# Splitting the transposed-probability evacuation between ScalarE and VectorE, with per-engine completion semaphores and a reordered step on both engines

A Trainium2 kernel in raw Bass, reviewed for correctness before it was run.

## The reference

~~~python
import numpy as np
import jax
import jax.numpy as jnp
def _softmax(x, axis=-1):
    return jax.nn.softmax(x, axis=axis)
def _gelu(x):
    return jax.nn.gelu(x, approximate=True)
def _silu(x):
    return jax.nn.silu(x)
def _sigmoid(x):
    return jax.nn.sigmoid(x)
def _layernorm(x, axis=-1, eps=1e-05):
    m = jnp.mean(x, axis=axis, keepdims=True)
    v = jnp.var(x, axis=axis, keepdims=True)
    return (x - m) / jnp.sqrt(v + eps)
def _scatter_add(tgt, idx, src, axis=0):
    return tgt.at[idx].add(src)
def _segment_sum(src, seg, n):
    return jax.ops.segment_sum(src, seg, n)
kernel_name = 'mk_seq_postln_d1_jaxref_r8_f4a712'
def setup_inputs(seed: int=0):
    np.random.seed(seed)
    _w = jnp.asarray
    def _L0_attn_setup():
        import jax, jax.numpy as jnp
        import numpy as np
        B, T, DM = (2, 256, 128)
        DH = 128
        NH = DM // DH
        ROTARY_BASE = 10000.0
        def fractional_rope(x, base):
            dh = x.shape[-1]
            rot, skip = jnp.split(x, 2, axis=-1)
            width = rot.shape[-1]
            half = width // 2
            t = rot.shape[-2]
            positions = jnp.arange(t)[:, None]
            dims = jnp.arange(half)
            ang_freqs = jnp.power(base, -dims / half)[None, :]
            radians = positions * ang_freqs
            cos = jnp.cos(radians).astype(x.dtype)
            sin = jnp.sin(radians).astype(x.dtype)
            even, odd = jnp.split(rot, 2, axis=-1)
            r_even = even * cos - odd * sin
            r_odd = even * sin + odd * cos
            return jnp.concatenate([r_even, r_odd, skip], axis=-1)
        key = jax.random.key(seed)
        ks = jax.random.split(key, 5)
        scale = (1.0 / DM) ** 0.5
        x = jax.random.normal(ks[0], (B, T, DM), dtype=jnp.float32)
        wq = jax.random.normal(ks[1], (NH, DM, DH), dtype=jnp.float32) * scale
        wk = jax.random.normal(ks[2], (NH, DM, DH), dtype=jnp.float32) * scale
        wv = jax.random.normal(ks[3], (NH, DM, DH), dtype=jnp.float32) * scale
        wo = jax.random.normal(ks[4], (NH * DH, DM), dtype=jnp.float32) * (1.0 / (NH * DH)) ** 0.5
        return {'x': x, 'wq': wq, 'wk': wk, 'wv': wv, 'wo': wo}
    _L0_attn_in = _L0_attn_setup()
    def _L0_ffn_setup():
        import jax, jax.numpy as jnp
        import numpy as np
        def _binarize(w):
            alpha = jax.lax.stop_gradient(jnp.mean(jnp.abs(w), axis=1, keepdims=True))
            bw = alpha * jnp.sign(w)
            return w + jax.lax.stop_gradient(bw - w)
        key = jax.random.key(seed)
        k1, k2, k3, k4, k5 = jax.random.split(key, 5)
        D, H = (128, 512)
        x = jax.random.normal(k1, (64, 196, D), dtype=jnp.float32)
        w1 = jax.random.normal(k2, (H, D), dtype=jnp.float32) * 0.02
        b1 = jax.random.normal(k3, (H,), dtype=jnp.float32) * 0.02
        w2 = jax.random.normal(k4, (D, H), dtype=jnp.float32) * 0.02
        b2 = jax.random.normal(k5, (D,), dtype=jnp.float32) * 0.02
        return {'x': x, 'w1': w1, 'b1': b1, 'w2': w2, 'b2': b2}
    _L0_ffn_in = _L0_ffn_setup()
    _d = {'L0_attn_x': _L0_attn_in['x'], 'L0_attn_wq': _L0_attn_in['wq'], 'L0_attn_wk': _L0_attn_in['wk'], 'L0_attn_wv': _L0_attn_in['wv'], 'L0_attn_wo': _L0_attn_in['wo'], 'L0_ffn_w1': _L0_ffn_in['w1'], 'L0_ffn_b1': _L0_ffn_in['b1'], 'L0_ffn_w2': _L0_ffn_in['w2'], 'L0_ffn_b2': _L0_ffn_in['b2']}
    _x0 = _d['L0_attn_x']
    _d['L0_attn_x'] = jax.random.normal(jax.random.fold_in(jax.random.key(seed), 1), (8, 1024, 128), dtype=_x0.dtype)
    del _x0
    return _d
def reference(L0_attn_x, L0_attn_wq, L0_attn_wk, L0_attn_wv, L0_attn_wo, L0_ffn_w1, L0_ffn_b1, L0_ffn_w2, L0_ffn_b2):
    def _L0_attn_ref(x, wq, wk, wv, wo):
        import jax, jax.numpy as jnp
        import numpy as np
        B, T, DM = (2, 256, 128)
        DH = 128
        NH = DM // DH
        ROTARY_BASE = 10000.0
        def fractional_rope(x, base):
            dh = x.shape[-1]
            rot, skip = jnp.split(x, 2, axis=-1)
            width = rot.shape[-1]
            half = width // 2
            t = rot.shape[-2]
            positions = jnp.arange(t)[:, None]
            dims = jnp.arange(half)
            ang_freqs = jnp.power(base, -dims / half)[None, :]
            radians = positions * ang_freqs
            cos = jnp.cos(radians).astype(x.dtype)
            sin = jnp.sin(radians).astype(x.dtype)
            even, odd = jnp.split(rot, 2, axis=-1)
            r_even = even * cos - odd * sin
            r_odd = even * sin + odd * cos
            return jnp.concatenate([r_even, r_odd, skip], axis=-1)
        b, t, dm = x.shape
        q = jnp.einsum('btd,hdk->bhtk', x, wq)
        k = jnp.einsum('btd,hdk->bhtk', x, wk)
        v = jnp.einsum('btd,hdk->bhtk', x, wv)
        q = fractional_rope(q, ROTARY_BASE)
        k = fractional_rope(k, ROTARY_BASE)
        inv_sqrt_dh = DH ** (-0.5)
        q = q * inv_sqrt_dh
        k = k * inv_sqrt_dh
        s = jnp.einsum('bhik,bhjk->bhij', q, k)
        i = jnp.arange(t)[:, None]
        j = jnp.arange(t)[None, :]
        mask = jnp.less(i, j).astype(s.dtype)
        s = s - 1e+30 * mask
        p = jax.nn.softmax(s, axis=-1)
        o = jnp.einsum('bhij,bhjv->bihv', p, v)
        o = jnp.reshape(o, (b, t, NH * DH))
        return jnp.einsum('bto,od->btd', o, wo)
    def _L0_ffn_ref(x, w1, b1, w2, b2):
        import jax, jax.numpy as jnp
        import numpy as np
        def _binarize(w):
            alpha = jax.lax.stop_gradient(jnp.mean(jnp.abs(w), axis=1, keepdims=True))
            bw = alpha * jnp.sign(w)
            return w + jax.lax.stop_gradient(bw - w)
        bw1 = _binarize(w1)
        h = jnp.einsum('bsd,hd->bsh', x, bw1) + b1
        h = jax.nn.gelu(h, approximate=False)
        bw2 = _binarize(w2)
        out = jnp.einsum('bsh,dh->bsd', h, bw2) + b2
        return out
    x = L0_attn_x
    x = _layernorm(x + _L0_attn_ref(x, L0_attn_wq, L0_attn_wk, L0_attn_wv, L0_attn_wo), axis=-1)
    x = _layernorm(x + _L0_ffn_ref(x, L0_ffn_w1, L0_ffn_b1, L0_ffn_w2, L0_ffn_b2), axis=-1)
    return x
_drawn_inputs = setup_inputs
def setup_inputs(seed=0):
    import zlib
    import numpy as np
    out = dict(_drawn_inputs(seed))
    spreads = {}
    factors = {'L0_attn_wq': 6.157, 'L0_attn_wk': 6.087, 'L0_ffn_b1': 8.0, 'L0_ffn_b2': 2.786}
    for name, (base, spread) in spreads.items():
        noise = np.random.default_rng([zlib.crc32(name.encode()), seed]).standard_normal(out[name].shape)
        drawn = base * np.exp(spread * noise) if base else spread * noise
        out[name] = jnp.asarray(drawn.astype(out[name].dtype))
    for name, factor in factors.items():
        out[name] = (out[name] * factor).astype(out[name].dtype)
    return out
~~~

## The kernel before

This version passed the check below.

~~~python
import numpy as np
import concourse.bass as bass
from concourse import mybir
from contextlib import ExitStack
F32 = mybir.dt.float32
F32R = mybir.dt.float32r
BF16 = mybir.dt.bfloat16
ALU = mybir.AluOpType
ACT = mybir.ActivationFunctionType
AX = mybir.AxisListType
LN_EPS = 1e-5
MASKED = -1e30
def attention_ffn_kernel(nc, x, wq, wk, wv, wo, w1, b1, w2, b2, cos_t, sin_t, out):
    B, T, D = x.shape
    H = w1.shape[0]
    P = 128
    NT = T // P
    NF = H // P
    BANK = 512
    TG = BANK // P
    NG = NT // TG
    ROT = D // 2
    HALF = ROT // 2
    ROW = [P * (r * (r + 1) // 2) for r in range(NT + 1)]
    KEYS = [TG * (g + 1) for g in range(NG)]
    NPT = sum(KEYS)
    LN_STEPS = 9
    MEAN, RSTD = 2, 8
    ctx = ExitStack()
    with ctx:
        def sb(name, shape, dt=F32):
            return ctx.enter_context(nc.sbuf_tensor(name, shape, dt))
        def sem(name):
            return ctx.enter_context(nc.semaphore(name))
        ident = sb("ident", [P, P])
        ident_bf = sb("ident_bf", [P, P], BF16)
        mask_bf = sb("mask_bf", [P, P], BF16)
        minus_half = sb("minus_half", [P, NT])
        halves_c = sb("halves_c", [P, 2, NT])
        inv_d_c = sb("inv_d_c", [P, NT])
        eps_c = sb("eps_c", [P, NT])
        cos_sb = sb("cos_sb", [P, NT, 2, ROT])
        sin_sb = sb("sin_sb", [P, NT, 2, ROT])
        wqk = sb("wqk", [P, 2 * D])
        wqk_hi = sb("wqk_hi", [P, 2 * D], F32R)
        wqk_lo = sb("wqk_lo", [P, 2 * D], F32R)
        wv_sb = sb("wv_sb", [P, D])
        wvT = sb("wvT", [P, D])
        wo_sb = sb("wo_sb", [P, D])
        wvo = sb("wvo", [P, D])
        w1_sb = sb("w1_sb", [P, NF, D])
        w2_sb = sb("w2_sb", [P, H])
        neg1 = sb("neg1", [P, NF, D])
        neg2 = sb("neg2", [P, H])
        sgn1 = sb("sgn1", [P, NF, D])
        sgn2 = sb("sgn2", [P, H])
        sgn1T = sb("sgn1T", [P, NF, P], F32R)
        sgn2T = sb("sgn2T", [P, NF, D], F32R)
        sum1 = sb("sum1", [P, NF])
        sum2 = sb("sum2", [P, 1])
        alpha1 = sb("alpha1", [P, NF])
        alpha2 = sb("alpha2", [P, 1])
        b1_sb = sb("b1_sb", [P, NF])
        b2_sb = sb("b2_sb", [P, 1])
        xq = sb("xq", [P, NT, D])
        xT_hi = sb("xT_hi", [P, T], F32R)
        xT_lo = sb("xT_lo", [P, T], F32R)
        rot_cos = sb("rot_cos", [P, NT * 2, ROT])
        rot_sin = sb("rot_sin", [P, NT * 2, ROT])
        qk_tok = sb("qk_tok", [P, NT * 2, D])
        qkT_hi = sb("qkT_hi", [P, 2, T], F32R)
        qkT_lo = sb("qkT_lo", [P, 2, T], F32R)
        xa = sb("xa", [P, NT, D])
        negmax = sb("negmax", [P, NT])
        rowsum = sb("rowsum", [P, NT])
        rinv = sb("rinv", [P, NT])
        prob = sb("prob", [P, ROW[NT]])
        probT = [sb(f"probT{g}", [P, KEYS[g], BANK]) for g in range(NG)]
        pxT = sb("pxT", [P, NG, BANK])
        res1 = sb("res1", [P, NT, D])
        stat1 = sb("stat1", [P, NT, 6])
        ln1 = sb("ln1", [P, LN_STEPS, NT])
        x1 = sb("x1", [P, NT, D])
        x1T_hi = sb("x1T_hi", [P, T], F32R)
        x1T_lo = sb("x1T_lo", [P, T], F32R)
        hid = sb("hid", [P, NF, T])
        hid_hi = sb("hid_hi", [P, NF, T], F32R)
        hid_lo = sb("hid_lo", [P, NF, T], F32R)
        yT = sb("yT", [P, T])
        res2 = sb("res2", [P, NT, D])
        stat2 = sb("stat2", [P, NT, 6])
        ln2 = sb("ln2", [P, LN_STEPS, NT])
        y_out = sb("y_out", [P, NT, D])
        wide = [ctx.enter_context(nc.psum_tensor(f"wide{i}", [P, 2 * BANK], F32)) for i in range(2)]
        turn = [ctx.enter_context(nc.psum_tensor(f"turn{i}", [P, BANK], F32)) for i in range(2)]
        acc = [ctx.enter_context(nc.psum_tensor(f"acc{i}", [P, BANK], F32)) for i in range(2)]
        s_wqk_in, s_w_in = sem("s_wqk_in"), sem("s_w_in")
        s_xq_in, s_xa_in, s_stored = sem("s_xq_in"), sem("s_xa_in"), sem("s_stored")
        s_const, s_prep, s_prep_pe, s_prep_dve, s_weights = (
            sem("s_const"), sem("s_prep"), sem("s_prep_pe"), sem("s_prep_dve"), sem("s_weights"))
        s_xT, s_qk, s_qkT = sem("s_xT"), sem("s_qk"), sem("s_qkT")
        s_score, s_probT, s_px, s_proj = sem("s_score"), sem("s_probT"), sem("s_px"), sem("s_proj")
        s_x1T, s_up, s_down, s_yT = sem("s_x1T"), sem("s_up"), sem("s_down"), sem("s_yT")
        s_xT_hi, s_skip, s_qkT_hi = sem("s_xT_hi"), sem("s_skip"), sem("s_qkT_hi")
        s_exp, s_probT_out, s_px_out = sem("s_exp"), sem("s_probT_out"), sem("s_px_out")
        s_x1T_hi, s_gelu, s_y_out = sem("s_x1T_hi"), sem("s_gelu"), sem("s_y_out")
        s_xT_lo, s_rot_mul, s_qkT_lo = sem("s_xT_lo"), sem("s_rot_mul"), sem("s_qkT_lo")
        s_max, s_rinv, s_res1, s_stat1, s_x1 = sem("s_max"), sem("s_rinv"), sem("s_res1"), sem("s_stat1"), sem("s_x1")
        s_x1T_lo, s_hid_hi, s_res2, s_stat2, s_y = sem("s_x1T_lo"), sem("s_hid_hi"), sem("s_res2"), sem("s_stat2"), sem("s_y")
        s_rot_add, s_hid_lo, s_ln1, s_ln2 = sem("s_rot_add"), sem("s_hid_lo"), sem("s_ln1"), sem("s_ln2")
        def at(per, c, k):
            return per * c[0] + (per * c[1] + k)
        def run_steps(eng, step):
            for b in range(-1, 3):
                step(b)
            with eng.Fori(3, B - 1) as b:
                step(b)
            for b in range(B - 1, B + 3):
                step(b)
        def stages(b):
            if not isinstance(b, int):
                return True, True, True, True, True
            return -1 <= b < B - 1, 0 <= b < B, 1 <= b <= B, 2 <= b <= B + 1, 3 <= b <= B + 2
        block = ctx.enter_context(nc.Block())
        @block.sync
        def _(sp):
            sp.dma_start(xq[:, :, :], x[0].rearrange("(n p) d -> p n d", p=P)).then_inc(s_xq_in, 16)
            sp.dma_start(wqk[:, 0:D], wq[0]).then_inc(s_wqk_in, 16)
            sp.dma_start(wqk[:, D:2 * D], wk[0]).then_inc(s_wqk_in, 16)
            for j in range(2):
                sp.dma_start(cos_sb[:, :, j, :], cos_t.rearrange("(n p) d -> p n d", p=P)).then_inc(s_w_in, 16)
                sp.dma_start(sin_sb[:, :, j, :], sin_t.rearrange("(n p) d -> p n d", p=P)).then_inc(s_w_in, 16)
            sp.dma_start(wv_sb[:, :], wv[0]).then_inc(s_w_in, 16)
            sp.dma_start(wo_sb[:, :], wo).then_inc(s_w_in, 16)
            sp.dma_start(w1_sb[:, :, :], w1.rearrange("(p f) d -> p f d", f=NF)).then_inc(s_w_in, 16)
            sp.dma_start(w2_sb[:, :], w2).then_inc(s_w_in, 16)
            sp.dma_start(b1_sb[:, :], b1.rearrange("(p f) -> p f", f=NF)).then_inc(s_w_in, 16)
            sp.dma_start(b2_sb[:, :], b2.rearrange("(p a) -> p a", a=1)).then_inc(s_w_in, 16)
            def step(b):
                has_q, has_a, _, _, has_z = stages(b)
                if has_q and has_a:
                    sp.wait_ge(s_xT, at(NG, (b, 0), NG))
                    sp.dma_start(xq[:, :, :], x[b + 1].rearrange("(n p) d -> p n d", p=P)).then_inc(s_xq_in, 16)
                if has_a:
                    if not (isinstance(b, int) and b == 0):
                        sp.wait_ge(s_res1, at(NT, (b, 0), 0))
                    sp.dma_start(xa[:, :, :], x[b].rearrange("(n p) d -> p n d", p=P)).then_inc(s_xa_in, 16)
                if has_z:
                    sp.wait_ge(s_y, at(1, (b, -3), 1))
                    sp.dma_start(out[b - 3].rearrange("(n p) d -> p n d", p=P), y_out[:, :, :]).then_inc(s_stored, 16)
            run_steps(sp, step)
            sp.wait_ge(s_stored, 16 * B)
        @block.gpsimd
        def _(pool):
            pool.memset(ident[:, :], 0.0).then_inc(s_const, 1)
            pool.memset(ident_bf[:, :], 0.0).then_inc(s_const, 1)
            pool.memset(mask_bf[:, :], 0.0).then_inc(s_const, 1)
            for c, value in ((minus_half[:, :], -0.5), (halves_c[:, :, :], 0.5), (inv_d_c[:, :], 1.0 / D),
                             (eps_c[:, :], LN_EPS)):
                pool.memset(c, value).then_inc(s_const, 1)
            pool.wait_ge(s_const, 7)
            for m in (ident, ident_bf):
                pool.affine_select(out=m[:, :], in_=m[:, :], compare_op=ALU.not_equal, fill=1.0,
                                   base=0, pattern=[[-1, P]], channel_multiplier=1).then_inc(s_const, 1)
            pool.affine_select(out=mask_bf[:, :], in_=mask_bf[:, :], compare_op=ALU.is_ge, fill=MASKED,
                               base=0, pattern=[[-1, P]], channel_multiplier=1).then_inc(s_const, 1)
            def norm_factors(stat, ln, done, c):
                def after(n):
                    pool.wait_ge(done, at(LN_STEPS, c, n))
                mean_e, m2_e, mean_o, m2_o = (stat[:, :, j] for j in (1, 2, 4, 5))
                total, diff, mean, half, m2, part, half2, var, rstd = (ln[:, j, :] for j in range(LN_STEPS))
                pool.tensor_tensor(total, mean_e, mean_o, ALU.add).then_inc(done, 1)
                pool.tensor_tensor(diff, mean_e, mean_o, ALU.subtract).then_inc(done, 1)
                pool.tensor_tensor(m2, m2_e, m2_o, ALU.add).then_inc(done, 1)
                after(2)
                pool.tensor_tensor(ln[:, 2:4, :], ln[:, 0:2, :], halves_c[:, :, :], ALU.mult).then_inc(done, 1)
                after(3)
                pool.tensor_tensor(part, m2, inv_d_c[:, :], ALU.mult).then_inc(done, 1)
                after(4)
                pool.tensor_tensor(half2, half, half, ALU.mult).then_inc(done, 1)
                after(6)
                pool.tensor_tensor(var, part, half2, ALU.add).then_inc(done, 1)
                after(7)
                pool.tensor_tensor(var, var, eps_c[:, :], ALU.add).then_inc(done, 1)
                after(8)
                pool.tensor_tensor(rstd, var, minus_half[:, :], ALU.pow).then_inc(done, 1)
            def step(b):
                has_q, has_a, has_f, has_o, has_z = stages(b)
                q, f, z = (b, 1), (b, -1), (b, -3)
                if has_z:
                    pool.wait_ge(s_stat2, at(1, z, 1))
                    norm_factors(stat2, ln2, s_ln2, z)
                if has_f:
                    pool.wait_ge(s_stat1, at(1, f, 1))
                    norm_factors(stat1, ln1, s_ln1, f)
                if has_q:
                    for h in range(NG):
                        rows = slice(2 * TG * h, 2 * TG * (h + 1))
                        pool.wait_ge(s_rot_mul, at(NG, q, h + 1))
                        pool.tensor_tensor(qk_tok[:, rows, 0:ROT], rot_cos[:, rows, :], rot_sin[:, rows, :],
                                           ALU.add).then_inc(s_rot_add, 1)
                if has_f:
                    for j in range(NF):
                        pool.wait_ge(s_hid_hi, at(NF, f, j + 1))
                        pool.tensor_tensor(hid_lo[:, j, :], hid[:, j, :], hid_hi[:, j, :].bitcast(F32),
                                           ALU.subtract).then_inc(s_hid_lo, 1)
            run_steps(pool, step)
        def slot_of_probT(g, j):
            return sum(KEYS[:g]) + j
        @block.tensor
        def _(pe):
            pe.wait_ge(s_const, 10)
            pe.wait_ge(s_w_in, 16 * 10)
            pe.transpose(acc[0][:, 0:P], wv_sb[:, :], ident[:, :]).then_inc(s_prep_pe, 1)
            pe.wait_ge(s_prep, 1)
            for f in range(NF):
                ins = pe.transpose(turn[0][:, f * P:(f + 1) * P], sgn1[:, f, :], ident[:, :])
            ins.then_inc(s_prep_pe, 1)
            pe.wait_ge(s_prep, 2)
            for f in range(NF):
                ins = pe.transpose(turn[1][:, f * P:(f + 1) * P], sgn2[:, :].rearrange("d (p f) -> d f p", f=NF)[:, f, :], ident[:, :])
            ins.then_inc(s_prep_pe, 1)
            pe.wait_ge(s_prep, 3)
            pe.matmul(acc[1][:, 0:D], wvT[:, :], wo_sb[:, :], start=True, stop=True).then_inc(s_prep_pe, 1)
            pe.wait_ge(s_weights, 1)
            def step(b):
                has_q, has_a, has_f, has_o, has_z = stages(b)
                q, a, f, o, z = (b, 1), (b, 0), (b, -1), (b, -2), (b, -3)
                def scores(r):
                    n = 1 if r < TG else 2
                    if r in (0, TG):
                        pe.wait_ge(s_qkT_hi, at(2 * NG, a, 2 * n))
                        pe.wait_ge(s_qkT_lo, at(2 * NG, a, 2 * n))
                    if r >= 2:
                        pe.wait_ge(s_exp, at(NT, a, r - 1))
                    elif has_o:
                        pe.wait_ge(s_gelu, at(NF, o, 3 + r))
                    me = slice(r * P, (r + 1) * P)
                    parts = [(qkT_hi, qkT_hi), (qkT_hi, qkT_lo), (qkT_lo, qkT_hi)]
                    for lo in range(0, (r + 1) * P, BANK):
                        hi = min(lo + BANK, (r + 1) * P)
                        diagonal = hi == (r + 1) * P
                        for n, (qp, kp) in enumerate(parts):
                            ins = pe.matmul(wide[r % 2][:, lo:hi], qp[:, 0, me], kp[:, 1, lo:hi],
                                            start=n == 0, stop=n == 2 and not diagonal)
                        if diagonal:
                            ins = pe.matmul(wide[r % 2][:, hi - P:hi], ident_bf[:, :], mask_bf[:, :],
                                            start=False, stop=True)
                    ins.then_inc(s_score, 1)
                def turn_x1(h):
                    pe.wait_ge(s_x1, at(NG, f, h + 1))
                    if has_a:
                        pe.wait_ge(s_probT_out, at(NPT, a, slot_of_probT(1, h) + 1))
                    else:
                        pe.wait_ge(s_res2, at(NG, o, h + 1))
                    for t in range(TG):
                        ins = pe.transpose(turn[h][:, t * P:(t + 1) * P], x1[:, TG * h + t, :], ident[:, :])
                    ins.then_inc(s_x1T, 1)
                def turn_prob(g, j):
                    u = slot_of_probT(g, j)
                    pe.wait_ge(s_exp, at(NT, a, TG * (g + 1)))
                    if g == 1 and j in (0, 1) and has_o:
                        pe.wait_ge(s_res2, at(NG, o, j + 1))
                    elif g == 1 and j in (0, 1):
                        pe.wait_ge(s_xT_lo, at(NG, q, j + 1))
                    elif g == 1 and j in (2, 3) and has_f:
                        pe.wait_ge(s_x1T_lo, at(NG, f, j - 1))
                    elif u >= 2:
                        pe.wait_ge(s_probT_out, at(NPT, a, u - 1))
                    for i in range(max(j, TG * g), TG * (g + 1)):
                        c = i - TG * g
                        ins = pe.transpose(turn[j % 2][:, c * P:(c + 1) * P],
                                           prob[:, ROW[i] + j * P:ROW[i] + (j + 1) * P], ident[:, :])
                    ins.then_inc(s_probT, 1)
                def weigh(g, j, c):
                    if g == 0 and j == 0:
                        pe.wait_ge(s_xa_in, at(16, c, 16))
                        if has_o:
                            pe.wait_ge(s_y_out, at(NG, o, 1))
                    pe.wait_ge(s_probT_out, at(NPT, c, slot_of_probT(g, j) + 1))
                    lo = max(j - TG * g, 0) * P
                    ins = pe.matmul(acc[g][:, lo:BANK], xa[:, j, :], probT[g][:, j, lo:BANK],
                                    start=j == 0, stop=j == KEYS[g] - 1)
                    if j == KEYS[g] - 1:
                        ins.then_inc(s_px, 1)
                def project_out(g, c):
                    pe.wait_ge(s_px_out, at(NG, c, g + 1))
                    for t in range(TG):
                        ins = pe.matmul(acc[g][:, t * D:(t + 1) * D], pxT[:, g, t * P:(t + 1) * P], wvo[:, :],
                                        start=True, stop=True)
                    ins.then_inc(s_proj, 1)
                def turn_x(h):
                    pe.wait_ge(s_xq_in, at(16, q, 16))
                    if has_a:
                        pe.wait_ge(s_probT_out, at(NPT, a, KEYS[0] - 1 + h))
                    for t in range(TG):
                        ins = pe.transpose(turn[h][:, t * P:(t + 1) * P], xq[:, TG * h + t, :], ident[:, :])
                    ins.then_inc(s_xT, 1)
                def up(j):
                    if j == 0:
                        pe.wait_ge(s_x1T_hi, at(NG, f, NG))
                        pe.wait_ge(s_x1T_lo, at(NG, f, NG))
                    if j >= 2:
                        pe.wait_ge(s_gelu, at(NF, f, j - 1))
                    elif has_q:
                        pe.wait_ge(s_rot_mul, at(NG, q, j + 1))
                        pe.wait_ge(s_skip, at(NG, q, j + 1))
                    elif has_a:
                        pe.wait_ge(s_exp, at(NT, a, NT - 1 + j))
                    else:
                        pe.wait_ge(s_gelu, at(NF, o, 3 + j))
                    for h in range(NG):
                        cols = slice(h * BANK, (h + 1) * BANK)
                        pe.matmul(wide[j % 2][:, cols], sgn1T[:, j, :], x1T_hi[:, cols], start=True, stop=False)
                        ins = pe.matmul(wide[j % 2][:, cols], sgn1T[:, j, :], x1T_lo[:, cols], start=False, stop=True)
                    ins.then_inc(s_up, 1)
                def project_qk(h):
                    pe.wait_ge(s_xT_hi, at(NG, q, h + 1))
                    pe.wait_ge(s_xT_lo, at(NG, q, h + 1))
                    if has_a:
                        pe.wait_ge(s_exp, at(NT, a, NT - 1 + h))
                    for t in range(TG):
                        me = slice((TG * h + t) * P, (TG * h + t + 1) * P)
                        cols = slice(t * 2 * D, (t + 1) * 2 * D)
                        pe.matmul(wide[h][:, cols], xT_hi[:, me], wqk_hi[:, :], start=True, stop=False)
                        pe.matmul(wide[h][:, cols], xT_hi[:, me], wqk_lo[:, :], start=False, stop=False)
                        ins = pe.matmul(wide[h][:, cols], xT_lo[:, me], wqk_hi[:, :], start=False, stop=True)
                    ins.then_inc(s_qk, 1)
                def down(h):
                    if has_f:
                        pe.wait_ge(s_res1, at(NT, f, TG * (h + 1)))
                    cols = slice(h * BANK, (h + 1) * BANK)
                    for j in range(NF):
                        pe.wait_ge(s_hid_hi, at(NF, o, j + 1))
                        pe.wait_ge(s_hid_lo, at(NF, o, j + 1))
                        pe.matmul(acc[h][:, :], sgn2T[:, j, :], hid_hi[:, j, cols], start=j == 0, stop=False)
                        ins = pe.matmul(acc[h][:, :], sgn2T[:, j, :], hid_lo[:, j, cols], start=False, stop=j == NF - 1)
                    ins.then_inc(s_down, 1)
                def turn_qk(n):
                    h = n // 2
                    pe.wait_ge(s_rot_add, at(NG, q, h + 1))
                    pe.wait_ge(s_skip, at(NG, q, h + 1))
                    if n >= 2:
                        pe.wait_ge(s_qkT_lo, at(2 * NG, q, n - 1))
                    elif has_a:
                        pe.wait_ge(s_probT_out, at(NPT, a, NPT - 1 + n))
                    for t in range(TG):
                        ins = pe.transpose(turn[n % 2][:, t * P:(t + 1) * P],
                                           qk_tok[:, 2 * (TG * h + t) + n % 2, :], ident[:, :])
                    ins.then_inc(s_qkT, 1)
                def turn_y(h):
                    pe.wait_ge(s_y_out, at(NG, o, h + 1))
                    if has_q:
                        pe.wait_ge(s_xT_lo, at(NG, q, h + 1))
                    elif has_a:
                        pe.wait_ge(s_probT_out, at(NPT, a, KEYS[0] - 1 + h))
                    for t in range(TG):
                        me = slice((TG * h + t) * P, (TG * h + t + 1) * P)
                        ins = pe.transpose(turn[h][:, t * P:(t + 1) * P], yT[:, me], ident[:, :])
                    ins.then_inc(s_yT, 1)
                if has_a:
                    scores(0)
                    scores(1)
                if has_f:
                    for j in range(3):
                        weigh(1, j, f)
                if has_a:
                    scores(2)
                if has_f:
                    weigh(1, 3, f)
                if has_a:
                    scores(3)
                if has_f:
                    weigh(1, 4, f)
                    weigh(1, 5, f)
                if has_a:
                    scores(4)
                if has_f:
                    weigh(1, 6, f)
                    weigh(1, 7, f)
                if has_a:
                    scores(5)
                    turn_prob(0, 0)
                    turn_prob(0, 1)
                if has_o:
                    down(0)
                if has_f:
                    project_out(1, f)
                if has_a:
                    scores(6)
                if has_o:
                    down(1)
                if has_a:
                    turn_prob(0, 2)
                    turn_prob(0, 3)
                    scores(7)
                if has_q:
                    turn_x(0)
                    turn_x(1)
                if has_a:
                    for j in range(4):
                        weigh(0, j, a)
                if has_o:
                    turn_y(0)
                    turn_y(1)
                if has_q:
                    project_qk(0)
                if has_a:
                    turn_prob(1, 0)
                    turn_prob(1, 1)
                    project_out(0, a)
                if has_f:
                    turn_x1(0)
                    turn_x1(1)
                if has_q:
                    project_qk(1)
                if has_a:
                    turn_prob(1, 2)
                    turn_prob(1, 3)
                if has_f:
                    up(0)
                if has_a:
                    turn_prob(1, 4)
                    turn_prob(1, 5)
                if has_f:
                    up(1)
                if has_a:
                    turn_prob(1, 6)
                    turn_prob(1, 7)
                if has_q:
                    turn_qk(0)
                    turn_qk(1)
                if has_f:
                    up(2)
                    up(3)
                if has_q:
                    turn_qk(2)
                    turn_qk(3)
            run_steps(pe, step)
        @block.scalar
        def _(act):
            def step(b):
                has_q, has_a, has_f, has_o, has_z = stages(b)
                q, a, f, o, z = (b, 1), (b, 0), (b, -1), (b, -2), (b, -3)
                def exponentials(r):
                    if r == 0 and not (isinstance(b, int) and b == 0):
                        act.wait_ge(s_rinv, at(1, a, 0))
                    act.wait_ge(s_max, at(NT, a, r + 1))
                    act.activation(prob[:, ROW[r]:ROW[r + 1]], wide[r % 2][:, 0:(r + 1) * P], ACT.Exp,
                                   bias=negmax[:, r:r + 1], accum_out=rowsum[:, r:r + 1]).then_inc(s_exp, 1)
                def probT_out(g, j):
                    act.wait_ge(s_probT, at(NPT, a, slot_of_probT(g, j) + 1))
                    lo = max(j - TG * g, 0) * P
                    act.activation(probT[g][:, j, lo:BANK], turn[j % 2][:, lo:BANK], ACT.Copy).then_inc(s_probT_out, 1)
                def high_part(dst, src, ready, per, c, k, done):
                    act.wait_ge(ready, at(per, c, k))
                    act.activation(dst, src, ACT.Copy).then_inc(done, 1)
                def gelu(j):
                    act.wait_ge(s_up, at(NF, f, j + 1))
                    act.activation(hid[:, j, :], wide[j % 2][:, :], ACT.Gelu, bias=b1_sb[:, j:j + 1],
                                   scale=alpha1[:, j:j + 1]).then_inc(s_gelu, 1)
                def px_out(g, c):
                    act.wait_ge(s_px, at(NG, c, g + 1))
                    act.activation(pxT[:, g, :], acc[g][:, :], ACT.Copy).then_inc(s_px_out, 1)
                def halves(h):
                    return slice(h * BANK, (h + 1) * BANK)
                def y_out_half(h):
                    act.wait_ge(s_down, at(NG, o, h + 1))
                    act.activation(yT[:, halves(h)], acc[h][:, :], ACT.Identity, bias=b2_sb[:, 0:1],
                                   scale=alpha2[:, 0:1]).then_inc(s_y_out, 1)
                def skipped(h):
                    act.wait_ge(s_rot_mul, at(NG, q, h + 1))
                    act.activation(qk_tok[:, 2 * TG * h:2 * TG * (h + 1), ROT:D],
                                   wide[h][:, :].rearrange("p (n d) -> p n d", d=D)[:, :, ROT:D],
                                   ACT.Copy).then_inc(s_skip, 1)
                def qkT_high(n):
                    high_part(qkT_hi[:, n % 2, halves(n // 2)], turn[n % 2][:, :], s_qkT, 2 * NG, q, n + 1, s_qkT_hi)
                if has_a:
                    for r in range(5):
                        exponentials(r)
                if has_f:
                    px_out(1, f)
                if has_a:
                    exponentials(5)
                    probT_out(0, 0)
                    probT_out(0, 1)
                if has_o:
                    y_out_half(0)
                if has_a:
                    exponentials(6)
                if has_o:
                    y_out_half(1)
                if has_a:
                    probT_out(0, 2)
                    probT_out(0, 3)
                    exponentials(7)
                if has_q:
                    for h in range(NG):
                        high_part(xT_hi[:, halves(h)], turn[h][:, :], s_xT, NG, q, h + 1, s_xT_hi)
                if has_a:
                    px_out(0, a)
                    probT_out(1, 0)
                    probT_out(1, 1)
                if has_q:
                    skipped(0)
                if has_f:
                    for h in range(NG):
                        high_part(x1T_hi[:, halves(h)], turn[h][:, :], s_x1T, NG, f, h + 1, s_x1T_hi)
                if has_a:
                    probT_out(1, 2)
                    probT_out(1, 3)
                if has_q:
                    skipped(1)
                if has_f:
                    if isinstance(b, int) and b == 1:
                        act.wait_ge(s_weights, 1)
                    gelu(0)
                if has_a:
                    probT_out(1, 4)
                    probT_out(1, 5)
                if has_f:
                    gelu(1)
                if has_a:
                    probT_out(1, 6)
                    probT_out(1, 7)
                if has_q:
                    qkT_high(0)
                    qkT_high(1)
                if has_f:
                    gelu(2)
                    gelu(3)
                if has_q:
                    qkT_high(2)
                    qkT_high(3)
            run_steps(act, step)
        @block.vector
        def _(dve):
            dve.wait_ge(s_wqk_in, 32)
            dve.tensor_scalar(wqk[:, 0:D], wqk[:, 0:D], 1.0 / D, None, ALU.mult).then_inc(s_prep_dve, 1)
            dve.wait_ge(s_prep_dve, 1)
            dve.tensor_copy(wqk_hi[:, :], wqk[:, :]).then_inc(s_prep_dve, 1)
            dve.wait_ge(s_prep_dve, 2)
            dve.tensor_tensor(wqk_lo[:, :], wqk[:, :], wqk_hi[:, :].bitcast(F32), ALU.subtract).then_inc(s_prep_dve, 1)
            dve.wait_ge(s_w_in, 16 * 10)
            dve.tensor_scalar(neg1[:, :, :], w1_sb[:, :, :], 0.0, None, ALU.is_lt).then_inc(s_prep_dve, 1)
            dve.tensor_scalar(neg2[:, :], w2_sb[:, :], 0.0, None, ALU.is_lt).then_inc(s_prep_dve, 1)
            dve.wait_ge(s_prep_dve, 5)
            dve.scalar_tensor_tensor(sgn1[:, :, :], w1_sb[:, :, :], 0.0, neg1[:, :, :], ALU.is_gt, ALU.subtract).then_inc(s_prep, 1)
            dve.scalar_tensor_tensor(sgn2[:, :], w2_sb[:, :], 0.0, neg2[:, :], ALU.is_gt, ALU.subtract).then_inc(s_prep, 1)
            dve.wait_ge(s_prep_pe, 1)
            dve.tensor_copy(wvT[:, :], acc[0][:, 0:P]).then_inc(s_prep, 1)
            dve.tensor_reduce(sum1[:, :], w1_sb[:, :, :], axis=AX.X, op=ALU.add, apply_absolute_value=True).then_inc(s_prep_dve, 1)
            dve.tensor_reduce(sum2[:, :], w2_sb[:, :], axis=AX.X, op=ALU.add, apply_absolute_value=True).then_inc(s_prep_dve, 1)
            dve.wait_ge(s_prep_dve, 7)
            dve.tensor_scalar(alpha1[:, :], sum1[:, :], 1.0 / D, None, ALU.mult)
            dve.tensor_scalar(alpha2[:, :], sum2[:, :], 1.0 / H, None, ALU.mult)
            dve.wait_ge(s_prep_pe, 2)
            dve.tensor_copy(sgn1T[:, :, :].rearrange("p f m -> p (f m)"), turn[0][:, :])
            dve.wait_ge(s_prep_pe, 3)
            dve.tensor_copy(sgn2T[:, :, :].rearrange("p f m -> p (f m)"), turn[1][:, :])
            dve.wait_ge(s_prep_pe, 4)
            dve.tensor_copy(wvo[:, :], acc[1][:, 0:D]).then_inc(s_weights, 1)
            def step(b):
                has_q, has_a, has_f, has_o, has_z = stages(b)
                q, a, f, o, z = (b, 1), (b, 0), (b, -1), (b, -2), (b, -3)
                def halves(h):
                    return slice(h * BANK, (h + 1) * BANK)
                def row_max(r):
                    dve.wait_ge(s_score, at(NT, a, r + 1))
                    dve.tensor_reduce(negmax[:, r:r + 1], wide[r % 2][:, 0:(r + 1) * P], axis=AX.X, op=ALU.max,
                                      negate=True).then_inc(s_max, 1)
                def low_part(dst, src, high, ready, per, c, k, done):
                    dve.wait_ge(ready, at(per, c, k))
                    dve.tensor_tensor(dst, src, high.bitcast(F32), ALU.subtract).then_inc(done, 1)
                def hidden_high(j, c):
                    dve.wait_ge(s_gelu, at(NF, c, j + 1))
                    dve.tensor_copy(hid_hi[:, j, :], hid[:, j, :]).then_inc(s_hid_hi, 1)
                def rotate(h):
                    rows = slice(2 * TG * h, 2 * TG * (h + 1))
                    pairs = wide[h][:, :].rearrange("p (n d) -> p n d", d=D)
                    cos_h = cos_sb[:, :, :, :].rearrange("p n j d -> p (n j) d")[:, rows, :]
                    sin_h = sin_sb[:, :, :, :].rearrange("p n j d -> p (n j) d")[:, rows, :]
                    dve.wait_ge(s_qk, at(NG, q, h + 1))
                    dve.tensor_tensor(rot_cos[:, rows, :], pairs[:, :, 0:ROT], cos_h, ALU.mult)
                    dve.tensor_tensor(rot_sin[:, rows, 0:HALF], pairs[:, :, HALF:ROT], sin_h[:, :, 0:HALF], ALU.mult)
                    dve.tensor_tensor(rot_sin[:, rows, HALF:ROT], pairs[:, :, 0:HALF], sin_h[:, :, HALF:ROT],
                                      ALU.mult).then_inc(s_rot_mul, 1)
                def residual1(g, c):
                    dve.wait_ge(s_proj, at(NG, c, g + 1))
                    dve.wait_ge(s_rinv, at(1, c, 1))
                    if g == 0 and has_f:
                        dve.wait_ge(s_x1, at(NG, f, NG))
                    for t in range(TG * g, TG * (g + 1)):
                        c = t - TG * g
                        dve.scalar_tensor_tensor(res1[:, t, :], acc[g][:, c * D:(c + 1) * D], rinv[:, t:t + 1],
                                                 xa[:, t, :], ALU.mult, ALU.add).then_inc(s_res1, 1)
                def residual2(h):
                    dve.wait_ge(s_yT, at(NG, o, h + 1))
                    if h == 0 and has_z:
                        dve.wait_ge(s_y, at(1, z, 1))
                    dve.tensor_tensor(res2[:, TG * h:TG * (h + 1), :],
                                      turn[h][:, :].rearrange("p (n d) -> p n d", d=D),
                                      x1[:, TG * h:TG * (h + 1), :], ALU.add).then_inc(s_res2, 1)
                def statistics(res, stat, ready, per, c, done):
                    dve.wait_ge(ready, at(per, c, per))
                    for t in range(NT):
                        ins = dve.bn_stats(stat[:, t, :], res[:, t, :])
                    ins.then_inc(done, 1)
                def normalize(dst, res, ln, t):
                    return dve.tensor_scalar(dst[:, t, :], res[:, t, :], ln[:, MEAN, t:t + 1],
                                             ln[:, RSTD, t:t + 1], ALU.subtract, ALU.mult)
                def qkT_low(n):
                    h, j = n // 2, n % 2
                    low_part(qkT_lo[:, j, halves(h)], turn[j][:, :], qkT_hi[:, j, halves(h)],
                             s_qkT_hi, 2 * NG, q, n + 1, s_qkT_lo)
                if has_o:
                    hidden_high(3, o)
                if has_a:
                    row_max(0)
                    row_max(1)
                if has_z:
                    statistics(res2, stat2, s_res2, NG, z, s_stat2)
                if has_a:
                    for r in range(2, 6):
                        row_max(r)
                if has_z:
                    dve.wait_ge(s_ln2, at(LN_STEPS, z, LN_STEPS))
                    if not (isinstance(b, int) and b == 3):
                        dve.wait_ge(s_stored, at(16, z, 0))
                    for t in range(NT):
                        ins = normalize(y_out, res2, ln2, t)
                    ins.then_inc(s_y, 1)
                if has_f:
                    residual1(1, f)
                if has_a:
                    row_max(6)
                if has_f:
                    statistics(res1, stat1, s_res1, NT, f, s_stat1)
                if has_a:
                    row_max(7)
                if has_q:
                    for h in range(NG):
                        low_part(xT_lo[:, halves(h)], turn[h][:, :], xT_hi[:, halves(h)], s_xT_hi, NG, q, h + 1, s_xT_lo)
                if has_o:
                    residual2(0)
                    residual2(1)
                if has_f:
                    dve.wait_ge(s_ln1, at(LN_STEPS, f, LN_STEPS))
                    if has_o:
                        dve.wait_ge(s_res2, at(NG, o, NG))
                    for h in range(NG):
                        for t in range(TG * h, TG * (h + 1)):
                            ins = normalize(x1, res1, ln1, t)
                        ins.then_inc(s_x1, 1)
                if has_a:
                    dve.wait_ge(s_exp, at(NT, a, NT))
                    if has_f:
                        dve.wait_ge(s_res1, at(NT, f, NT))
                    dve.reciprocal(rinv[:, :], rowsum[:, :]).then_inc(s_rinv, 1)
                if has_q:
                    rotate(0)
                if has_a:
                    residual1(0, a)
                if has_f:
                    for h in range(NG):
                        low_part(x1T_lo[:, halves(h)], turn[h][:, :], x1T_hi[:, halves(h)], s_x1T_hi, NG, f, h + 1, s_x1T_lo)
                if has_q:
                    rotate(1)
                if has_f:
                    hidden_high(0, f)
                    hidden_high(1, f)
                if has_q:
                    qkT_low(0)
                    qkT_low(1)
                if has_f:
                    hidden_high(2, f)
                if has_q:
                    qkT_low(2)
                    qkT_low(3)
            run_steps(dve, step)
def rotation_tables(T, D, base=10000.0):
    half = D // 4
    freqs = np.power(np.float32(base), -np.arange(half, dtype=np.float32) / np.float32(half), dtype=np.float32)
    radians = np.arange(T, dtype=np.float32)[:, None] * freqs[None, :]
    cos, sin = np.cos(radians), np.sin(radians)
    return (np.concatenate([cos, cos], axis=1).astype(np.float32),
            np.concatenate([-sin, sin], axis=1).astype(np.float32))
_INS = ['L0_attn_x', 'L0_attn_wq', 'L0_attn_wk', 'L0_attn_wv', 'L0_attn_wo',
        'L0_ffn_w1', 'L0_ffn_b1', 'L0_ffn_w2', 'L0_ffn_b2']
def kernel(**inputs):
    import concourse.bacc as _bacc
    from concourse.bass_utils import run_bass_kernel_spmd as _run
    nc = _bacc.Bacc("TRN2", target_bir_lowering=False, num_devices=1)
    given = {name: np.ascontiguousarray(inputs[name]) for name in _INS}
    given["cos"], given["sin"] = rotation_tables(given['L0_attn_x'].shape[1], given['L0_attn_x'].shape[2])
    arrays, args = {}, []
    for name, a in given.items():
        arrays[f"in_{name}_dram"] = a
        args.append(nc.dram_tensor(f"in_{name}_dram", a.shape, mybir.dt.from_np(a.dtype), kind="ExternalInput").ap())
    shape = given['L0_attn_x'].shape
    args.append(nc.dram_tensor("out_0_dram", shape, F32, kind="ExternalOutput").ap())
    attention_ffn_kernel(nc, *args)
    r = _run(nc, [arrays], core_ids=[0])
    return r.results[0]["out_0_dram"]
~~~

## The change

The change relieves ScalarE in the pipelined step by giving the last four of the twelve probability-transpose evacuations, key blocks 4 to 7 of the second query group, to VectorE. The single semaphore `s_probT_out` becomes `s_probT_act` (eight per batch) and `s_probT_dve` (four per batch), and TensorE picks the one to wait on from the slot number. Both engines' programs are also reordered: ScalarE evacuates the next batch's transposed x before the last exponential and the transposed x1 before `skipped(0)`. VectorE takes the low half of x1 before the first-group residual.

~~~diff
--- before.py
+++ after.py
@@ -23,8 +23,10 @@
     HALF = ROT // 2
     ROW = [P * (r * (r + 1) // 2) for r in range(NT + 1)]
     KEYS = [TG * (g + 1) for g in range(NG)]
     NPT = sum(KEYS)
+    ACT_PT = NPT - 4
+    DVE_PT = NPT - ACT_PT
     LN_STEPS = 9
     MEAN, RSTD = 2, 8
     ctx = ExitStack()
     with ctx:
@@ -101,12 +103,13 @@
         s_xT, s_qk, s_qkT = sem("s_xT"), sem("s_qk"), sem("s_qkT")
         s_score, s_probT, s_px, s_proj = sem("s_score"), sem("s_probT"), sem("s_px"), sem("s_proj")
         s_x1T, s_up, s_down, s_yT = sem("s_x1T"), sem("s_up"), sem("s_down"), sem("s_yT")
         s_xT_hi, s_skip, s_qkT_hi = sem("s_xT_hi"), sem("s_skip"), sem("s_qkT_hi")
-        s_exp, s_probT_out, s_px_out = sem("s_exp"), sem("s_probT_out"), sem("s_px_out")
+        s_exp, s_probT_act, s_px_out = sem("s_exp"), sem("s_probT_act"), sem("s_px_out")
         s_x1T_hi, s_gelu, s_y_out = sem("s_x1T_hi"), sem("s_gelu"), sem("s_y_out")
         s_xT_lo, s_rot_mul, s_qkT_lo = sem("s_xT_lo"), sem("s_rot_mul"), sem("s_qkT_lo")
         s_max, s_rinv, s_res1, s_stat1, s_x1 = sem("s_max"), sem("s_rinv"), sem("s_res1"), sem("s_stat1"), sem("s_x1")
+        s_probT_dve = sem("s_probT_dve")
         s_x1T_lo, s_hid_hi, s_res2, s_stat2, s_y = sem("s_x1T_lo"), sem("s_hid_hi"), sem("s_res2"), sem("s_stat2"), sem("s_y")
         s_rot_add, s_hid_lo, s_ln1, s_ln2 = sem("s_rot_add"), sem("s_hid_lo"), sem("s_ln1"), sem("s_ln2")
         def at(per, c, k):
             return per * c[0] + (per * c[1] + k)
@@ -249,14 +252,20 @@
                     ins.then_inc(s_score, 1)
                 def turn_x1(h):
                     pe.wait_ge(s_x1, at(NG, f, h + 1))
                     if has_a:
-                        pe.wait_ge(s_probT_out, at(NPT, a, slot_of_probT(1, h) + 1))
+                        wait_probT_read(1, h)
                     else:
                         pe.wait_ge(s_res2, at(NG, o, h + 1))
                     for t in range(TG):
                         ins = pe.transpose(turn[h][:, t * P:(t + 1) * P], x1[:, TG * h + t, :], ident[:, :])
                     ins.then_inc(s_x1T, 1)
+                def wait_probT_read(g, j):
+                    u = slot_of_probT(g, j)
+                    if u < ACT_PT:
+                        pe.wait_ge(s_probT_act, at(ACT_PT, a, u + 1))
+                    else:
+                        pe.wait_ge(s_probT_dve, at(DVE_PT, a, u + 1 - ACT_PT))
                 def turn_prob(g, j):
                     u = slot_of_probT(g, j)
                     pe.wait_ge(s_exp, at(NT, a, TG * (g + 1)))
                     if g == 1 and j in (0, 1) and has_o:
@@ -265,9 +274,9 @@
                         pe.wait_ge(s_xT_lo, at(NG, q, j + 1))
                     elif g == 1 and j in (2, 3) and has_f:
                         pe.wait_ge(s_x1T_lo, at(NG, f, j - 1))
                     elif u >= 2:
-                        pe.wait_ge(s_probT_out, at(NPT, a, u - 1))
+                        wait_probT_read(g if j >= 2 else g - 1, j - 2 if j >= 2 else KEYS[g - 1] - 2 + j)
                     for i in range(max(j, TG * g), TG * (g + 1)):
                         c = i - TG * g
                         ins = pe.transpose(turn[j % 2][:, c * P:(c + 1) * P],
                                            prob[:, ROW[i] + j * P:ROW[i] + (j + 1) * P], ident[:, :])
@@ -276,9 +285,13 @@
                     if g == 0 and j == 0:
                         pe.wait_ge(s_xa_in, at(16, c, 16))
                         if has_o:
                             pe.wait_ge(s_y_out, at(NG, o, 1))
-                    pe.wait_ge(s_probT_out, at(NPT, c, slot_of_probT(g, j) + 1))
+                    u = slot_of_probT(g, j)
+                    if u < ACT_PT:
+                        pe.wait_ge(s_probT_act, at(ACT_PT, c, u + 1))
+                    else:
+                        pe.wait_ge(s_probT_dve, at(DVE_PT, c, u + 1 - ACT_PT))
                     lo = max(j - TG * g, 0) * P
                     ins = pe.matmul(acc[g][:, lo:BANK], xa[:, j, :], probT[g][:, j, lo:BANK],
                                     start=j == 0, stop=j == KEYS[g] - 1)
                     if j == KEYS[g] - 1:
@@ -291,9 +304,9 @@
                     ins.then_inc(s_proj, 1)
                 def turn_x(h):
                     pe.wait_ge(s_xq_in, at(16, q, 16))
                     if has_a:
-                        pe.wait_ge(s_probT_out, at(NPT, a, KEYS[0] - 1 + h))
+                        wait_probT_read(0, KEYS[0] - 2 + h)
                     for t in range(TG):
                         ins = pe.transpose(turn[h][:, t * P:(t + 1) * P], xq[:, TG * h + t, :], ident[:, :])
                     ins.then_inc(s_xT, 1)
                 def up(j):
@@ -342,9 +355,9 @@
                     pe.wait_ge(s_skip, at(NG, q, h + 1))
                     if n >= 2:
                         pe.wait_ge(s_qkT_lo, at(2 * NG, q, n - 1))
                     elif has_a:
-                        pe.wait_ge(s_probT_out, at(NPT, a, NPT - 1 + n))
+                        wait_probT_read(1, KEYS[1] - 2 + n)
                     for t in range(TG):
                         ins = pe.transpose(turn[n % 2][:, t * P:(t + 1) * P],
                                            qk_tok[:, 2 * (TG * h + t) + n % 2, :], ident[:, :])
                     ins.then_inc(s_qkT, 1)
@@ -352,9 +365,9 @@
                     pe.wait_ge(s_y_out, at(NG, o, h + 1))
                     if has_q:
                         pe.wait_ge(s_xT_lo, at(NG, q, h + 1))
                     elif has_a:
-                        pe.wait_ge(s_probT_out, at(NPT, a, KEYS[0] - 1 + h))
+                        wait_probT_read(0, KEYS[0] - 2 + h)
                     for t in range(TG):
                         me = slice((TG * h + t) * P, (TG * h + t + 1) * P)
                         ins = pe.transpose(turn[h][:, t * P:(t + 1) * P], yT[:, me], ident[:, :])
                     ins.then_inc(s_yT, 1)
@@ -450,9 +463,9 @@
                                    bias=negmax[:, r:r + 1], accum_out=rowsum[:, r:r + 1]).then_inc(s_exp, 1)
                 def probT_out(g, j):
                     act.wait_ge(s_probT, at(NPT, a, slot_of_probT(g, j) + 1))
                     lo = max(j - TG * g, 0) * P
-                    act.activation(probT[g][:, j, lo:BANK], turn[j % 2][:, lo:BANK], ACT.Copy).then_inc(s_probT_out, 1)
+                    act.activation(probT[g][:, j, lo:BANK], turn[j % 2][:, lo:BANK], ACT.Copy).then_inc(s_probT_act, 1)
                 def high_part(dst, src, ready, per, c, k, done):
                     act.wait_ge(ready, at(per, c, k))
                     act.activation(dst, src, ACT.Copy).then_inc(done, 1)
                 def gelu(j):
@@ -492,21 +505,21 @@
                     y_out_half(1)
                 if has_a:
                     probT_out(0, 2)
                     probT_out(0, 3)
-                    exponentials(7)
                 if has_q:
                     for h in range(NG):
                         high_part(xT_hi[:, halves(h)], turn[h][:, :], s_xT, NG, q, h + 1, s_xT_hi)
                 if has_a:
+                    exponentials(7)
                     px_out(0, a)
                     probT_out(1, 0)
                     probT_out(1, 1)
-                if has_q:
-                    skipped(0)
                 if has_f:
                     for h in range(NG):
                         high_part(x1T_hi[:, halves(h)], turn[h][:, :], s_x1T, NG, f, h + 1, s_x1T_hi)
+                if has_q:
+                    skipped(0)
                 if has_a:
                     probT_out(1, 2)
                     probT_out(1, 3)
                 if has_q:
@@ -514,16 +527,10 @@
                 if has_f:
                     if isinstance(b, int) and b == 1:
                         act.wait_ge(s_weights, 1)
                     gelu(0)
-                if has_a:
-                    probT_out(1, 4)
-                    probT_out(1, 5)
                 if has_f:
                     gelu(1)
-                if has_a:
-                    probT_out(1, 6)
-                    probT_out(1, 7)
                 if has_q:
                     qkT_high(0)
                     qkT_high(1)
                 if has_f:
@@ -571,8 +578,12 @@
                                       negate=True).then_inc(s_max, 1)
                 def low_part(dst, src, high, ready, per, c, k, done):
                     dve.wait_ge(ready, at(per, c, k))
                     dve.tensor_tensor(dst, src, high.bitcast(F32), ALU.subtract).then_inc(done, 1)
+                def probT_copy(g, j):
+                    dve.wait_ge(s_probT, at(NPT, a, slot_of_probT(g, j) + 1))
+                    lo = max(j - TG * g, 0) * P
+                    dve.tensor_copy(probT[g][:, j, lo:BANK], turn[j % 2][:, lo:BANK]).then_inc(s_probT_dve, 1)
                 def hidden_high(j, c):
                     dve.wait_ge(s_gelu, at(NF, c, j + 1))
                     dve.tensor_copy(hid_hi[:, j, :], hid[:, j, :]).then_inc(s_hid_hi, 1)
                 def rotate(h):
@@ -658,15 +669,18 @@
                         dve.wait_ge(s_res1, at(NT, f, NT))
                     dve.reciprocal(rinv[:, :], rowsum[:, :]).then_inc(s_rinv, 1)
                 if has_q:
                     rotate(0)
-                if has_a:
-                    residual1(0, a)
                 if has_f:
                     for h in range(NG):
                         low_part(x1T_lo[:, halves(h)], turn[h][:, :], x1T_hi[:, halves(h)], s_x1T_hi, NG, f, h + 1, s_x1T_lo)
+                if has_a:
+                    residual1(0, a)
                 if has_q:
                     rotate(1)
+                if has_a:
+                    for j in range(4, 8):
+                        probT_copy(1, j)
                 if has_f:
                     hidden_high(0, f)
                     hidden_high(1, f)
                 if has_q:
~~~

## The check

The check is the build for the chip, then a run in the instruction-level simulator with its race detector on. The run must end, and the outputs must be finite and agree with the reference within bounds. The ways it can end:

A. it passes
B. a data race: two accesses to the same memory (SBUF, PSUM or DRAM) that nothing orders, a PSUM bank conflict among them
C. a semaphore race: a wait that different increments can meet, or an increment or clear that is not ordered with a wait and can change what the wait sees
D. deadlock or hang: instructions wait on each other for ever, whether the build finds the cycle, the simulator stops, or the run times out
E. NaN or inf turns up in an output or on the way
F. wrong values: finite, but they differ from the reference by more than the check allows
G. a read of memory that was never written or still holds another tile's data, or an access out of bounds
H. the build refuses the kernel: no space, an operand or instruction that the hardware rules do not allow, or a check of the builder such as low-precision accumulation
I. the chip stops the program with an error

## The review, before the run

Constants: NT=8, NG=2, TG=4, KEYS=[4,8], NPT=12, ACT_PT=8, DVE_PT=4, B=8.

**Semaphore counts.** In each `has_a` step ScalarE increments `s_probT_act` for (0,0..3) and (1,0..3), slots 0–7. VectorE increments `s_probT_dve` for (1,4..7), slots 8–11. That is 8 and 4 per batch, matching `at(ACT_PT, ...)` and `at(DVE_PT, ...)`. Each semaphore has one incrementing engine. `s_probT` still rises by 12 on TensorE; ScalarE waits for 1–8 and VectorE for 9–12 of each batch.

**The two `turn` banks, steady step.**
- `turn_x` waits for act 3/4, which are (0,2) and (0,3).
- `turn_y` waits for `s_xT_lo`.
- `turn_prob(1,0/1)` waits for `s_res2`.
- `turn_x1` waits for act 5/6.
- `turn_prob(1,2/3)` waits for `s_x1T_lo`.
- `turn_prob(1,4/5)` reaches `wait_probT_read(1, 2/3)`, act 7/8.
- `turn_prob(1,6/7)` waits for dve 1/2.
- `turn_qk(0/1)` waits for dve 3/4.

Each is the previous reader of that bank, so none of these rewrites puts two engines on a bank.

**Edge steps.**
- b=0 has no f: `turn_prob(1,2)` falls through to act 5, correct.
- b=7 has no q: `turn_y` uses act 3/4, and `up(0)`/`up(1)` use `s_exp` 7/8.
- b=8 has neither q nor a, so `turn_y` has no direct wait on the bank, whose last reader is now VectorE. TensorE has already passed `weigh(1,6,f)` and `weigh(1,7,f)`, which wait for dve 3 and 4. Closed.

**Overwriting `probT[1]` slots 4–7.** The old readers are `weigh(1,4..7,f)`. The last increments `s_px`, ScalarE's `px_out(1,f)` follows, then `project_out(1,f)` and `s_proj`. VectorE waits on that in `residual1(1,f)`, earlier in the same step than `probT_copy`.

**Overwriting `prob`.** ScalarE no longer waits for `turn_prob(1,4..7)`. The next batch's exponentials wait for `s_max`, which VectorE raises after `probT_copy(1,7)` waited for `s_probT` 12. Ordered.

**Deadlock.**
- ScalarE `xT_hi` before `exponentials(7)`: `turn_x` follows `scores(7)`, which needs only `exp(5)`. `project_qk(0)` needs `exp(6)`. The first TensorE wait on `exp(7)` comes later, at `turn_prob(1,0)`.
- `skipped(0)` after `x1T_hi`: the `rotate(0)` it waits for precedes `x1T_lo` on VectorE, and `s_skip` is first needed at `up(0)`.
- VectorE reaches `probT_copy(1,4)` after `x1T_lo`, `residual1(0,a)` and `rotate(1)`. These need `turn_x1`, `project_out(0,a)` and `project_qk(1)`, all before `turn_prob(1,4)` on TensorE.
- `turn_prob(1,6)` needs only the copy of (1,4). `up(1)` needs `rotate(1)` and `skipped(1)`, neither behind a later TensorE instruction. No cycle.

**Moved `residual1(0,a)`.** It still waits for `s_proj`, `s_rinv` and `s_x1`. The order of `s_res1` increments is unchanged. The next writer of `acc[0]` is normally `down(0)` in the next step, held by `s_res1`. At b=1 there is no `down`; `weigh(0,0)` comes after `scores(0)` waited for `qkT_low`, which VectorE runs after this residual.

**`acc[1]` reuse.** `weigh(1,0)` waits for act 5, and `y_out_half(1)` precedes that evacuation on ScalarE. This still holds because slot 4 stayed on ScalarE.

**`wide` banks.** `project_qk(1)` waits for `s_exp` 8, `skipped` follows `rotate` through `s_rot_mul`, and `up` waits for both. Safe.

**Operands and numerics.** The copy is fp32 PSUM to fp32 SBUF over the same `lo:BANK` range the transposes wrote. The Trainium skill's PSUM page allows VectorE such a read. No values change and no unwritten column is read.

**Build.** There is one more semaphore, about 48 in all, and no new memory. `wait_probT_read` is defined below `turn_x1` but before any call.

The least trusted place is VectorE's long run before `probT_copy(1,4)`, which TensorE now depends on mid-step, together with the drain step b=8, where the `turn` reuse is covered only indirectly. Both close.

Chances: A 89%, B 4%, C 1%, D 3%, E 0.5%, F 1%, G 0.5%, H 0.7%, I 0.3%.

Forecast: A.

## The result

The version passed the check.

## Why

The change moves four evacuations to another engine, splits one counter into two and reorders two in-order programs. Each part holds on code lines.

**Counts.** With NPT=12, `ACT_PT` is 8 and `DVE_PT` is 4. ScalarE keeps `probT_out` for slots 0–7 and VectorE's `for j in range(4, 8): probT_copy(1, j)` covers slots 8–11. Each batch therefore adds exactly 8 and 4, from one engine per semaphore. TensorE subtracts the offset in `at(DVE_PT, a, u + 1 - ACT_PT)`. Without that subtraction, slot 11 of batch 7 would wait for 4·7+12=40, while the semaphore ends at 32: a hang.

**The `turn` banks.** The last reader of a batch's probability transposes there is now VectorE. `turn_qk(0)` and `turn_qk(1)` wait through `wait_probT_read(1, KEYS[1] - 2 + n)`, slots 10 and 11, so dve 3 and 4. Waiting for act 8 there would only have covered (1,3), leaving the copies of (1,6) and (1,7) unordered against the new transposes. In step 8, which has neither q nor a, `turn_y` has no direct wait on the bank. The earlier `weigh(1, 6, f)` and `weigh(1, 7, f)` wait for dve 3 and 4 and close it.

**Reuse of `probT[1]`.** VectorE's `residual1(1, f)` waits on `s_proj`, which follows every `weigh(1, j, f)` through `s_px` and `s_px_out`. It stands before `probT_copy` in the same step.

**Reuse of `prob`.** The next batch's `exponentials` wait for `s_max`. VectorE raises it only after `probT_copy(1, 7)` has waited for the twelfth `s_probT`.

**Position of the copies.** In TensorE order, `up(1)` stands before `turn_prob(1, 6)`. In VectorE order, `rotate(1)` stands before the copies. In a step with q, `up(1)` needs `s_rot_mul` from `rotate(1)`. Had the four copies come first, VectorE would wait at `probT_copy(1, 6)` for a transpose behind `up(1)`, and `up(1)` for a rotation behind that copy: a deadlock.

**Position of `exponentials(7)`.** It now follows the `xT_hi` copies. From ScalarE, `turn_x` itself waits only for act 3 and 4, which are earlier there. `turn_prob(1, 0)` needs `s_exp` 8, and ScalarE evacuates it with `probT_out(1, 0)`, after `exponentials(7)`. Putting the exponential behind that evacuation would have closed a cycle.

**`acc[0]`.** The delayed `residual1(0, a)` still precedes `down(0)` through `s_res1`. In step 1, which has no `down`, `scores(0)` waits for `qkT_low`, which VectorE runs after that residual.

What the evidence does not settle: only the pass is shown. The slips above are read from the code and not run. No time is shown, so whether the split made the kernel faster is open.

## On a chip

No chip run is shown, so speed and measured output there are open. The Trainium skill's page "PSUM — Partial Sum Buffer" says that two engines touching one bank and quadrant together raise an error and can return wrong data, so the semaphore waits on the `turn` banks must hold under real timing, which the code supports but no run on a chip confirms.

## The review in hindsight

The forecast was right. The deciding step was listing, for each `turn` bank, the previous reader at the rewrites from `turn_x` to `turn_qk(0/1)`, then repeating it for three edge steps whose stage flags differ. That led to step 8, where `turn_y` has no direct wait, and to the `weigh(1,6,f)` and `weigh(1,7,f)` waits that cover it.

The deadlock part also checked the right thing: what each waiting VectorE and ScalarE instruction needs, and whether TensorE issues it earlier. "`up(1)` needs `rotate(1)` and `skipped(1)`, neither behind a later TensorE instruction" is the line that clears the placement of the copies.

One argument is thinner than it could be. For `acc[1]`, the review names only `y_out_half(1)`. In step 2 the previous reader of `acc[1]` is step 1's `residual1(1, f)` on VectorE, since step 1 has no `down`. `scores(0)` waiting for `qkT_low` closes that one too, so the conclusion stands.

## What to carry to other kernels

When part of a producer's work moves to another engine and its counter is split, recompute every threshold per semaphore and find again, for each buffer, which engine reads last before the next write. Include the fill and drain steps, where a direct wait may be missing and an earlier wait must cover it. Before moving an instruction in an in-order program, check, through every engine, that nothing it waits for depends on what now stands behind it, and that nothing it now stands behind depends on it.
